# A change to a kernel

A Trainium2 kernel in Tile for eight cores. Each change is traced through the code before it is run; then its result is given, and at the end why.

## The reference

~~~python
import numpy as np
import jax
import jax.numpy as jnp
def _softmax(x, axis=-1):
    return jax.nn.softmax(x, axis=axis)
def _gelu(x):
    return jax.nn.gelu(x, approximate=True)
def _silu(x):
    return jax.nn.silu(x)
def _sigmoid(x):
    return jax.nn.sigmoid(x)
def _layernorm(x, axis=-1, eps=1e-05):
    m = jnp.mean(x, axis=axis, keepdims=True)
    v = jnp.var(x, axis=axis, keepdims=True)
    return (x - m) / jnp.sqrt(v + eps)
def _scatter_add(tgt, idx, src, axis=0):
    return tgt.at[idx].add(src)
def _segment_sum(src, seg, n):
    return jax.ops.segment_sum(src, seg, n)
kernel_name = 'mk_prb_d1_jaxref_r8_0e9f28'
def setup_float32(seed: int=0):
    np.random.seed(seed)
    _w = jnp.asarray
    def _L0_attn_setup():
        import jax, jax.numpy as jnp
        import numpy as np
        N_EMBD = 128
        N_HEAD = 16
        HEAD_DIM = N_EMBD // N_HEAD
        LATENT_DIM = N_EMBD // 2
        B, T = (4, 256)
        key = jax.random.key(0)
        ks = jax.random.split(key, 5)
        def init(k, fan_in, fan_out):
            bound = 1.0 / np.sqrt(fan_in)
            return jax.random.uniform(k, (fan_in, fan_out), jnp.float32, -bound, bound)
        return {'x': jax.random.normal(ks[0], (B, T, N_EMBD), jnp.float32), 'Wc_down': init(ks[1], N_EMBD, LATENT_DIM), 'Wq_up': init(ks[2], LATENT_DIM, N_EMBD), 'Wkv_up': init(ks[3], LATENT_DIM, 2 * HEAD_DIM), 'Wc_proj': init(ks[4], N_EMBD, N_EMBD)}
    _L0_attn_in = _L0_attn_setup()
    def _L0_ffn_setup():
        import jax, jax.numpy as jnp
        import numpy as np
        B, S, D = (2, 256, 128)
        E, K, DFF = (8, 2, 4 * 128)
        EPS_GATE = 1e-08
        EPS_LN = 1e-05
        key = jax.random.key(0)
        ks = jax.random.split(key, 4)
        scaled = lambda k, shape, fan: jax.random.normal(k, shape, jnp.float32) / np.sqrt(fan).astype(np.float32)
        return {'x': jax.random.normal(ks[0], (B, S, D), jnp.float32), 'Wg': scaled(ks[1], (D, E), D), 'bg': jnp.zeros((E,), jnp.float32), 'W1': scaled(ks[2], (E, D, DFF), D), 'b1': jnp.zeros((E, DFF), jnp.float32), 'W2': scaled(ks[3], (E, DFF, D), DFF), 'b2': jnp.zeros((E, D), jnp.float32), 'gamma': jnp.ones((D,), jnp.float32), 'beta': jnp.zeros((D,), jnp.float32)}
    _L0_ffn_in = _L0_ffn_setup()
    _d = {'L0_attn_x': _L0_attn_in['x'], 'L0_attn_Wc_down': _L0_attn_in['Wc_down'], 'L0_attn_Wq_up': _L0_attn_in['Wq_up'], 'L0_attn_Wkv_up': _L0_attn_in['Wkv_up'], 'L0_attn_Wc_proj': _L0_attn_in['Wc_proj'], 'L0_ffn_Wg': _L0_ffn_in['Wg'], 'L0_ffn_bg': _L0_ffn_in['bg'], 'L0_ffn_W1': _L0_ffn_in['W1'], 'L0_ffn_b1': _L0_ffn_in['b1'], 'L0_ffn_W2': _L0_ffn_in['W2'], 'L0_ffn_b2': _L0_ffn_in['b2'], 'L0_ffn_gamma': _L0_ffn_in['gamma'], 'L0_ffn_beta': _L0_ffn_in['beta']}
    _x0 = _d['L0_attn_x']
    _d['L0_attn_x'] = jax.random.normal(jax.random.fold_in(jax.random.key(0), 1), (16, 512, 128), dtype=_x0.dtype)
    del _x0
    return _d
def reference_float32(L0_attn_x, L0_attn_Wc_down, L0_attn_Wq_up, L0_attn_Wkv_up, L0_attn_Wc_proj, L0_ffn_Wg, L0_ffn_bg, L0_ffn_W1, L0_ffn_b1, L0_ffn_W2, L0_ffn_b2, L0_ffn_gamma, L0_ffn_beta):
    def _L0_attn_ref(x, Wc_down, Wq_up, Wkv_up, Wc_proj):
        import jax, jax.numpy as jnp
        import numpy as np
        N_EMBD = 128
        N_HEAD = 16
        HEAD_DIM = N_EMBD // N_HEAD
        LATENT_DIM = N_EMBD // 2
        B, T = (4, 256)
        Bsz, Tlen, C = x.shape
        latent = x @ Wc_down
        q = (latent @ Wq_up).reshape(Bsz, Tlen, N_HEAD, HEAD_DIM)
        kv = latent @ Wkv_up
        k, v = (kv[..., :HEAD_DIM], kv[..., HEAD_DIM:])
        scale = 1.0 / np.sqrt(HEAD_DIM)
        att = jnp.einsum('bthd,bsd->bhts', q, k) * scale
        causal = jnp.tril(jnp.ones((Tlen, Tlen), dtype=bool))
        att = jnp.where(causal[None, None], att, -jnp.inf)
        att = jax.nn.softmax(att, axis=-1)
        y = jnp.einsum('bhts,bsd->bthd', att, v).reshape(Bsz, Tlen, C)
        return y @ Wc_proj
    def _L0_ffn_ref(x, Wg, bg, W1, b1, W2, b2, gamma, beta):
        import jax, jax.numpy as jnp
        import numpy as np
        B, S, D = (2, 256, 128)
        E, K, DFF = (8, 2, 4 * 128)
        EPS_GATE = 1e-08
        EPS_LN = 1e-05
        b, s, d = x.shape
        xf = x.reshape(-1, d)
        T = xf.shape[0]
        num_experts = Wg.shape[1]
        logits = xf @ Wg + bg
        w = jax.nn.softmax(logits, axis=-1)
        top_w, top_idx = jax.lax.top_k(w, K)
        top_w = top_w / (top_w.sum(axis=-1, keepdims=True) + EPS_GATE)
        cw = jnp.zeros((T, num_experts), xf.dtype).at[jnp.arange(T)[:, None], top_idx].add(top_w)
        out = jnp.zeros_like(xf)
        for e in range(num_experts):
            h = jax.nn.gelu(xf @ W1[e] + b1[e], approximate=False)
            y = h @ W2[e] + b2[e]
            out = out + cw[:, e:e + 1] * y
        mu = out.mean(axis=-1, keepdims=True)
        var = out.var(axis=-1, keepdims=True)
        out = (out - mu) / jnp.sqrt(var + EPS_LN) * gamma + beta
        return out.reshape(b, s, d)
    x = L0_attn_x
    xn = _layernorm(x, axis=-1)
    x = x + _L0_attn_ref(xn, L0_attn_Wc_down, L0_attn_Wq_up, L0_attn_Wkv_up, L0_attn_Wc_proj) + _L0_ffn_ref(xn, L0_ffn_Wg, L0_ffn_bg, L0_ffn_W1, L0_ffn_b1, L0_ffn_W2, L0_ffn_b2, L0_ffn_gamma, L0_ffn_beta)
    return x
_drawn_inputs = setup_float32
def setup_float32(seed=0):
    import zlib
    import numpy as np
    out = dict(_drawn_inputs(seed))
    spreads = {'L0_ffn_bg': (0.0, 0.435),
     'L0_ffn_b1': (0.0, 0.8),
     'L0_ffn_b2': (0.0, 0.605),
     'L0_ffn_gamma': (1.0, 0.6),
     'L0_ffn_beta': (0.0, 0.8)}
    factors = {'L0_attn_Wc_down': 3.915,
     'L0_attn_Wq_up': 8.0,
     'L0_attn_Wkv_up': 3.992,
     'L0_attn_Wc_proj': 3.981}
    for name, (base, spread) in spreads.items():
        noise = np.random.default_rng([zlib.crc32(name.encode()), seed]).standard_normal(out[name].shape)
        drawn = base * np.exp(spread * noise) if base else spread * noise
        out[name] = jnp.asarray(drawn.astype(out[name].dtype))
    for name, factor in factors.items():
        out[name] = (out[name] * factor).astype(out[name].dtype)
    return out
def setup_inputs():
    return {k: jnp.asarray(v).astype(jnp.bfloat16) for k, v in setup_float32(0).items()}
def reference(**inputs):
    out = reference_float32(**{k: v.astype(jnp.float32) for k, v in inputs.items()})
    return jax.tree.map(lambda v: v.astype(jnp.bfloat16), out)
~~~

## The kernel

This version passes the check below. Parts that the changes do not touch are left out, as marked.

~~~python
import numpy as np
import ml_dtypes
import concourse.bass as bass
import concourse.tile as tile
from concourse import mybir
F32 = mybir.dt.float32
BF = mybir.dt.bfloat16
F16 = mybir.dt.float16
ACTF = mybir.ActivationFunctionType
ALU = mybir.AluOpType
AX = mybir.AxisListType
NB = 2
# ... lines 13 to 18 stand in the diff
MANUAL = {mybir.EngineType.PE, mybir.EngineType.Activation, mybir.EngineType.DVE}
def _consts(nc):
    ident = np.eye(128, dtype=np.float16)
    p = np.arange(128)
    r = np.arange(32)
    em = np.zeros((128, 4, 128), np.float32)
    for a in range(4):
# ... lines 26 to 36 stand in the diff
    wx = np.zeros((4, 8, 128), np.float32)
    for a in range(4):
        ind[a] = np.tile(t // 32 == a, 8)
        dm[p % 32 == 28 + a, :] = np.where(t // 32 > a, -BIG, 0.0)[None, :]
        wx[a, 0:2, p % 32 == 28 + a] = BIG
        for i in range(3):
            wx[a, 2 + 2 * i:4 + 2 * i, p % 32 == 24 + i] = -1.0
# ... lines 44 to 58 stand in the diff
            tc.psum_pool(name="ps", bufs=1) as ps:
        x_sb = ap.tile([128, NTB, 128], BF, name="x_sb")
        xv = x_d.rearrange("b (i p) c -> p (b i) c", p=128)
        for h in range(4):
            (nc.sync if h % 2 == 0 else nc.scalar).dma_start(out=x_sb[:, 2 * h:2 * h + 2, :], in_=xv[:, 2 * h:2 * h + 2, :])
# ... lines 64 to 70 stand in the diff
        nc.scalar.activation(out=warm[:], in_=warm[:], func=ACTF.Gelu)
        def load(name, shape, dt, src):
            t = wp.tile(shape, dt, name=name)
            nc.sync.dma_start(out=t[:], in_=src)
# ... lines 75 to 83 stand in the diff
        latT = ap.tile([68, NB, 512], F16, name="latT")
        nc.sync.dma_start(out=latT[64:68].rearrange("p b t -> p (b t)"), in_=d_ind[:, :])
        wall = wp.tile([68, 8, 4, 32], BF, name="wall")
        nc.gpsimd.memset(wall[0:64], 0.0)
        nc.sync.dma_start(out=wall[64:68].rearrange("p x j r -> p x (j r)"), in_=d_wx[:, :].rearrange("p (x r) -> p x r", x=8))
        wqv = wq[:].rearrange("p (j i d) -> p j i d", j=4, i=4)
        nc.gpsimd.tensor_copy(out=wall[0:64, 0, :, 0:24].rearrange("p j (i d) -> p j i d", i=3), in_=wqv[:, :, 0:3, :])
        nc.gpsimd.tensor_copy(out=wall[0:64, 1, :, 0:8], in_=wqv[:, :, 3, :])
# ... lines 92 to 108 stand in the diff
        m_all = ap.tile([128, NTB, 160], F16, name="m_all")
        nc.gpsimd.memset(m_all[:], 0.0)
        vaug = ap.tile([128, NTB, 16], F16, name="vaug")
        nc.gpsimd.memset(vaug[:], 1.0)
        with tc.manual_schedule(engines=MANUAL):
            def rstd_of(var_ap, n, tag):
# ... lines 115 to 121 stand in the diff
            qx = ap.tile([128, 2, NB, 512], F16, name="qx")
            km = ap.tile([128, NB, 3, 512], F16, name="km")
            kd = ap.tile([128, NB, 3, 512], F16, name="kd")
            wav = wall[:].rearrange("p x j r -> p x (j r)")
            stats = []
            def big():
                return ps.tile([128, 2, 512], F32, tag="a", bufs=2, name="big")
            for b in range(NB):
                st = kp.tile([128, 4, 6], F32, tag="st")
                mv = kp.tile([128, 4, 2], F32, tag="mv")
                for i in range(4):
                    nc.vector.bn_stats(out=st[:, i, :], in_=x_sb[:, 4 * b + i, :])
                for i in range(4):
                    nc.vector.bn_aggr(out=mv[:, i, :], in_=st[:, i, :])
# ... lines 136 to 138 left out
                tp = ps.tile([128, 4, 128], F16, tag="sm", bufs=1, name="tp")
# ... lines 140 to 145 left out
                lp = ps.tile([64, 512], F32, tag="sm", bufs=1, name="lp")
# ... lines 147 to 157 left out
                vp = ps.tile([128, 4, 8], F32, tag="sm", bufs=1, name="vp")
# ... lines 159 to 176 left out
            b1h = ap.tile([32, 128], F16, name="b1h")
            b1T = ap.tile([128, 32], F32, name="b1T")
            def b1_job():
                nc.vector.tensor_copy(out=b1h[:], in_=b1r[:])
                b1p = ps.tile([128, 32], F16, tag="sm", bufs=1, name="b1p")
                nc.tensor.transpose(out=b1p[:], in_=b1h[:], identity=ident[0:32, 0:32])
                nc.vector.tensor_copy(out=b1T[:], in_=b1p[:])
# ... lines 184 to 186 left out
            ixf = ap.tile([128, NTB, 2], F32, name="ixf")
            pe8 = ap.tile([128, NTB, 8], F32, name="pe8")
            th = ap.tile([128, NTB, 8], F32, name="th")
            sm = ap.tile([128, NTB], F32, name="sm")
# ... lines 191 to 201 stand in the diff
                for t in range(NTB):
                    nc.tensor.matmul(gp[:, t, :], lhsT=xT[:, t, :], rhs=wg[:], start=(t == 0), stop=(t == NTB - 1),
                                     skip_group_check=True)
                nc.vector.tensor_tensor(out=lg[:], in0=gp[:], in1=bgb[:, None, :].broadcast_to([128, NTB, 8]), op=ALU.add)
            gate_steps.append(gate_0)
# ... lines 207 to 209 left out
            gate_steps.append(gate_1)
            def gate_2():
                nc.vector.tensor_copy(out=ixf[:], in_=ix8[:, :, 0:2])
            gate_steps.append(gate_2)
            def gate_3():
                nc.vector.tensor_tensor(out=pe8[:], in0=mx8[:], in1=mx8[:, :, 0:1].broadcast_to([128, NTB, 8]), op=ALU.subtract)
            gate_steps.append(gate_3)
            def gate_4():
                nc.scalar.activation(out=th[:], in_=pe8[:], func=ACTF.Tanh, scale=0.5)
            gate_steps.append(gate_4)
            def gate_5():
                nc.vector.tensor_scalar(out=pe8[:], in0=th[:], scalar1=-1.0, scalar2=1.0, op0=ALU.mult, op1=ALU.add)
            gate_steps.append(gate_5)
            def gate_6():
                nc.vector.reciprocal(out=pe8[:], in_=pe8[:])
            gate_steps.append(gate_6)
            def gate_7():
                nc.vector.scalar_tensor_tensor(out=pe8[:], in0=th[:], scalar=1.0, in1=pe8[:], op0=ALU.add, op1=ALU.mult)
            gate_steps.append(gate_7)
            def gate_8():
                nc.vector.tensor_reduce(out=sm[:], in_=pe8[:], axis=AX.X, op=ALU.add)
            gate_steps.append(gate_8)
            def gate_9():
                nc.vector.reciprocal(out=rsm[:], in_=sm[:])
            gate_steps.append(gate_9)
            def gate_10():
                nc.vector.tensor_tensor(out=w12[:], in0=pe8[:, :, 0:2], in1=rsm[:, :, None].broadcast_to([128, NTB, 2]), op=ALU.mult)
            gate_steps.append(gate_10)
            def gate_11():
                nc.vector.tensor_reduce(out=den[:], in_=w12[:], axis=AX.X, op=ALU.add)
            gate_steps.append(gate_11)
            def gate_12():
                nc.vector.tensor_scalar(out=den[:], in0=den[:], scalar1=1e-8, scalar2=None, op0=ALU.add)
            gate_steps.append(gate_12)
            def gate_13():
                nc.vector.reciprocal(out=den[:], in_=den[:])
            gate_steps.append(gate_13)
# ... lines 247 to 276 stand in the diff
            tq = proj(0, (0, 1))
            nc.scalar.copy(out=qx[:, :, 0, :], in_=tq[:])
# ... lines 279 to 284 left out
            tk = proj(0, (4, 6))
            nc.scalar.copy(out=km[:, 0, 1:3, :], in_=tk[:])
# ... lines 287 to 327 stand in the diff
                    nc.vector.bn_stats(out=st[:, t, :], in_=acc[:, t, :])
                for t in range(NTB):
                    nc.vector.bn_aggr(out=mv[:, t, :], in_=st[:, t, :])
                rs = rstd_of(mv[:, :, 1], NTB, "f")
                for t in range(NTB):
                    nc.vector.tensor_scalar(out=acc[:, t, :], in0=acc[:, t, :], scalar1=mv[:, t, 0:1],
                                            scalar2=rs[:, t:t + 1], op0=ALU.subtract, op1=ALU.mult)
                nc.gpsimd.tensor_tensor(out=acc[:], in0=acc[:], in1=gam[:, None, :].broadcast_to([128, NTB, 128]), op=ALU.mult)
                nc.gpsimd.tensor_tensor(out=acc[:], in0=acc[:], in1=xb[:], op=ALU.add)
            osb = [ap.tile([128, NB, 128], BF, name=f"osb{n}") for n in range(NT)]
            every = [ap.tile([128, 8, NB, 128], BF, name=f"every{n}") for n in range(NT)]
            out_v = out.rearrange("(r b) (i p) c -> i p r b c", r=8, p=128)
            n_out = [0] * NT
            yT_all = ap.tile([128, NTB, 128], F16, name="yT_all")
# ... lines 342 to 390 left out
                mp = ps.tile([128, 2, 128], F16, tag="sm", bufs=1, name="mp")
# ... lines 392 to 396 left out
            def s2_parts(b, tb, sb, J0, q2, P):
# ... lines 398 to 414 left out
                def fin():
                    nc.scalar.activation(out=P[:, sb, 4 * J0:4 * J0 + 8, :].rearrange("p (j i) t -> p j i t", j=2), in_=ts, func=ACTF.Exp,
                                         scale=float(1.0 / np.sqrt(8.0)))
# ... lines 418 to 422 left out
            def fin_a(b, tb, ya):
                rl = kp.tile([128, 16], F32, tag="rl", name="rl")
                nc.vector.reciprocal(out=rl[:], in_=ya[:, :, 8])
                yn = kp.tile([128, 16, 8], F16, tag="yn", name="yn")
                nc.vector.tensor_tensor(out=yn[:], in0=ya[:, :, 0:8], in1=rl[:, :, None].broadcast_to([128, 16, 8]), op=ALU.mult)
                return yn
            def fin_b(b, tb, yn):
                yt_p = ps.tile([128, 128], F16, tag="sm", bufs=1, name="yt_p")
                nc.tensor.transpose(out=yt_p[:], in_=yn[:].rearrange("p a b -> p (a b)"), identity=ident[:])
                nc.vector.tensor_copy(out=yT_all[:, 4 * b + tb, :], in_=yt_p[:])
            def out_job(g):
                op = ps.tile([128, 128], F32, tag="sm", bufs=1, name="op")
                nc.tensor.matmul(op[:], lhsT=yT_all[:, g, :], rhs=wpj[:], start=True, stop=True)
                b, tb = divmod(g, NT)
                nc.vector.tensor_tensor(out=osb[tb][:, b, :], in0=op[:], in1=acc[:, g, :], op=ALU.add)
                n_out[tb] += 1
                if n_out[tb] == NB:
                    cc.remote_dma_broadcast_einops(every[tb][:].rearrange("p r b c -> p r (b c)"), osb[tb][:].rearrange("p b c -> p (b c)"),
                                                   remote_sem=cc.sems[tb], repeat="R p f -> S p R f")
# ... lines 442 to 456 stand in the diff
                for n, (b, tb) in enumerate(steps):
                    for i0 in {3: (0, 3, 1, 2), 2: (0, 3, 1, 2), 1: (0, 2), 0: (0,)}[tb]:
                        for J0 in (0, 2):
# ... lines 460 to 468 stand in the diff
                pvq = list(range(len(steps)))
                fin_pending, outs_q = [], []
                mq = list(range(len(steps)))
                b1_parts = list(finish_b1_steps)
                sm_free = 0.0
                norm_at = None
                def use(pe, eng, durs, bufs, ready=0.0):
                    idx = sorted(range(len(bufs)), key=lambda i: bufs[i])[:len(durs)]
                    st = max(T["PE"], ready, bufs[idx[-1]])
                    T["PE"] = st + pe
                    for i, d in zip(idx, durs):
                        T[eng] = max(T[eng], T["PE"] + 0.1) + d
                        bufs[i] = T[eng] + 0.1
                    return T[eng]
                while s1q or hq or yq or s2q or pvq or fin_pending or outs_q or norm_at is None:
                    pe = T["PE"]
                    d1, d2 = sorted(D)[:2]
                    a1 = min(A)
                    cand = []
                    s2_ok = bool(s2q) and s2q[0][0] in q2_at and not hq and s2q[0][0] <= pvq[0] + 1
# ... lines 489 to 499 stand in the diff
                        cand.append((max(pe, s1_end[mq[0]], sm_free), -1.0, "m"))
                    if pvq and pvq[0] in ex_end:
                        cand.append((max(pe, ex_end[pvq[0]], sm_free), -2.0, "pv"))
                    if fin_pending:
# ... lines 504 to 511 stand in the diff
                        x1 = x2 = None
                        if s1q and s2_ok and max(d2, s2_at) <= max(pe, st) + 0.35:
                            x1, x2 = s1q[0], s2q[0]
                            if x1[2] == x2[2]:
                                if len(s2q) > 1 and s2q[1][:2] == x2[:2]:
                                    x2 = s2q[1]
                                elif len(s1q) > 1 and s1q[1][:2] == x1[:2]:
                                    x1 = s1q[1]
                        elif name == "s1":
# ... lines 521 to 524 left out
                        if x1:
                            b, tb = steps[x1[0]]
                            while b == 1 and b1_parts:
# ... lines 528 to 539 left out
                        if x1:
                            dd = 0.6 if steps[x1[0]][1] != 2 else 0.47
                            e = use(pt, "DVE", (dd, dd), D)
# ... lines 543 to 546 left out
                            if b1_parts and T["DVE"] > 2.0:
                                b1_parts.pop(0)()
                                T["PE"] += 0.5
                                T["DVE"] = max(T["DVE"], T["PE"]) + 1.0
                        if x2:
                            e = use(pt, "ACT", (0.92,), A, q2_at[x2[0]]) + 0.1
                            s2_left[x2[0]] -= 1
# ... lines 554 to 569 stand in the diff
                        q2s[n] = m_job(*steps[n])
                        T["PE"] = st + 0.2
                        T["DVE"] = max(T["DVE"], T["PE"] + 0.1) + 0.25
                        sm_free = q2_at[n] = T["DVE"] + 0.1
                    elif name == "pv":
                        n = pvq.pop(0)
                        b, tb = steps[n]
                        ya = ps.tile([128, 16, 9], F32, tag="sm", bufs=1, name="ya")
                        for sb in range(tb + 1):
                            pv_job(b, tb, sb, Ps[n], ya)
                        T["PE"] = st + 0.1 + 0.45 * (tb + 1)
                        yn = fin_a(b, tb, ya)
                        T["DVE"] = max(T["DVE"], T["PE"] + 0.1) + 0.45
                        sm_free = T["DVE"] + 0.1
                        fin_pending.append((T["DVE"] + 0.1, b, tb, yn))
                    elif name == "fin":
                        _, b, tb, yn = fin_pending.pop(0)
# ... lines 587 to 591 left out
                    elif name == "out":
                        _, g = outs_q.pop(0)
# ... lines 594 to 597 left out
            with tc.collective(replica_groups=[list(range(8))], shared_outs=[e[:] for e in every], sems=NT) as cc:
                nc.gpsimd.tensor_tensor(out=xb[:], in0=x_sb[:], in1=bet[:, None, :].broadcast_to([128, NTB, 128]), op=ALU.add)
                schedule()
~~~

## The check

Each version is built for the chip and then run in the instruction-level simulator with its race detector on. The run must end, and the outputs must be finite and agree with the reference within bounds. A version can fail by a data race, a semaphore race, a deadlock, NaN or inf, wrong values, a read of memory that it has not written, or a refusal by the build. The simulator fills memory that was never written with NaN and refuses most reads of bytes that still belong to an earlier tile. Tile gives a tile its slot at its first write; tiles of one tag take their slots in the order in which the code first writes them, while other ready work may be reordered; a deadlock over slots is found when the kernel is built.

## Change 1, to the kernel above

~~~diff
--- before.py
+++ after.py
@@ -13,6 +13,7 @@
 NT = 4
 NTB = NB * NT
 NE = 8
+NT256 = 15
 def input_shard_spec():
     return {"L0_attn_x": (("core_a", "core_b", "hbm"), None, None)}
 BIG = 59904.0
@@ -26,11 +27,16 @@
         em[p, a, 32 * a + p % 32] = 1.0
     tri1 = np.where(r[None, :] > (p % 32)[:, None], -1e30, 0.0)
     tri2 = np.where(r[None, :] < (p % 32)[:, None], -1e30, 0.0)
-    big = np.concatenate([em.reshape(128, -1), tri1, tri2], 1)
-    pm = np.zeros((128, 16), np.float32)
-    pm[:, 6:14] = np.arange(8)[None, :]
-    pm[:, 14] = -0.5
-    pm[:, 15] = np.e
+    pm = np.zeros((128, 112), np.float32)
+    pm[:, 0:8] = np.arange(8)
+    pm[:, 8] = -0.5
+    pm[:, 16:24] = 256.0 * np.arange(8)
+    pm[:, 24:88] = 256.0 * np.tril(np.ones((8, 8)), -1).reshape(1, 64)
+    pm[:, 88:112] = 256.0 * np.arange(24)
+    low = np.triu(np.ones((128, 128)), 1)
+    iota = np.tile(np.arange(NT256 * 8, dtype=np.float16), (128, 1))
+    tok = (p[:, None] + 128 * np.arange(8)[None, :]).astype(np.float16)
+    big = np.concatenate([em.reshape(128, -1), tri1, tri2, low], 1)
     t = np.arange(128)
     ind = np.zeros((4, 1024), np.float16)
     dm = np.zeros((128, 128), np.float16)
@@ -44,15 +50,16 @@
             for c in range(4):
                 if a > c:
                     wx[a, 3 + 2 * i, p % 32 == 28 + c] = -BIG
-    return (nc.inline_tensor(np.concatenate([ident, dm], 1), name="c_ih"),
+    return (nc.inline_tensor(np.concatenate([ident, dm, iota, tok], 1), name="c_ih"),
             nc.inline_tensor(big.astype(ml_dtypes.bfloat16), name="c_big"),
             nc.inline_tensor(pm, name="c_pm"),
             nc.inline_tensor(ind, name="c_ind"),
-            nc.inline_tensor(wx.astype(ml_dtypes.bfloat16).reshape(4, 1024), name="c_wx"))
+            nc.inline_tensor(wx.astype(ml_dtypes.bfloat16).reshape(4, 1024), name="c_wx"),
+            nc.inline_tensor(np.ones((1, 1024), np.float16), name="c_one"))
 def kernel(tc, ins, outs):
     nc = tc.nc
     out = outs[0]
-    d_ih, d_big, d_pm, d_ind, d_wx = _consts(nc)
+    d_ih, d_big, d_pm, d_ind, d_wx, d_one = _consts(nc)
     x_d = ins["L0_attn_x"]
     with tc.sbuf_pool(name="w", bufs=1) as wp, tc.sbuf_pool(name="act", bufs=1) as ap, \
             tc.sbuf_pool(name="work", bufs=3) as kp, tc.sbuf_pool(name="pp", bufs=2) as pp, \
@@ -64,7 +71,7 @@
         wz = wp.tile([128, 512], BF, name="wz")
         nc.vector.memset(wz[:], 0.0)
         wps = ps.tile([128, 512], F32, tag="sm", bufs=1, name="wps")
-        for i in range(10):
+        for i in range(12):
             nc.tensor.matmul(wps[:], lhsT=wz[:, 0:128], rhs=wz[:], start=True, stop=True)
         warm = wp.tile([128, 1], F32, name="warm")
         nc.vector.memset(warm[:], 0.0)
@@ -75,9 +82,9 @@
             return t
         def row_bc(name, n):
             return ins[name].rearrange("(o e) -> o e", o=1).broadcast_to([128, n])
-        pm = load("pm", [128, 16], F32, d_pm[:, :])
-        cih = load("cih", [128, 2, 128], F16, d_ih[:, :].rearrange("p (a b) -> p a b", a=2))
-        ident, dm = cih[:, 0], cih[:, 1]
+        pm = load("pm", [128, 112], F32, d_pm[:, :])
+        cih = load("cih", [128, 384], F16, d_ih[:, :])
+        ident, dm, iota, tok = cih[:, 0:128], cih[:, 128:256], cih[:, 256:376], cih[:, 376:384]
         wc = load("wc", [128, 64], BF, ins["L0_attn_Wc_down"][:, :])
         wkv = load("wkv", [64, 16], BF, ins["L0_attn_Wkv_up"][:, :])
         wq = load("wq", [64, 128], BF, ins["L0_attn_Wq_up"][:, :])
@@ -92,17 +99,27 @@
         for i in range(3):
             for v in range(2):
                 nc.gpsimd.tensor_copy(out=wall[0:64, 2 + 2 * i + v, :, 8 * i:8 * i + 8], in_=wkv[:, None, 0:8].broadcast_to([64, 4, 8]))
-        cbig = load("cbig", [128, 576], BF, d_big[:, :])
+        cbig = load("cbig", [128, 704], BF, d_big[:, :])
         em = cbig[:, 0:512].rearrange("p (a t) -> p a t", a=4)
-        tri1, tri2 = cbig[:, 512:544], cbig[:, 544:576]
-        b1r = load("b1r", [32, 128], BF, ins["L0_ffn_b1"].rearrange("e (k p) -> (e k) p", p=128))
+        tri1, tri2, low = cbig[:, 512:544], cbig[:, 544:576], cbig[:, 576:704]
         wg = load("wg", [128, 8], BF, ins["L0_ffn_Wg"][:, :])
         bgb = load("bgb", [128, 8], BF, row_bc("L0_ffn_bg", 8))
-        w1s, w2s = [], []
-        for q in range(4):
-            w1s.append(load(f"w1_{q}", [128, 2, 512], BF, ins["L0_ffn_W1"][2 * q:2 * q + 2].rearrange("e c f -> c e f")))
-            w2s.append(load(f"w2_{q}", [128, 2, 4, 128], BF, ins["L0_ffn_W2"][2 * q:2 * q + 2].rearrange("e (k p) c -> p e k c", p=128)))
+        w1 = wp.tile([128, NE, 512], BF, name="w1")
+        w1b = wp.tile([128, NE, 512], BF, name="w1b")
+        w1h = wp.tile([128, NE, 512], F16, name="w1h")
+        w2 = wp.tile([128, NE, 4, 128], BF, name="w2")
+        nc.gpsimd.memset(w1b[96:128], 0.0)
+        for q in range(2):
+            e4 = slice(4 * q, 4 * q + 4)
+            nc.sync.dma_start(out=w1[0:127, e4], in_=ins["L0_ffn_W1"][e4, 0:127].rearrange("e c f -> c e f"))
+            nc.sync.dma_start(out=w1[127:128, e4], in_=ins["L0_ffn_b1"][e4].rearrange("(o e) f -> o e f", o=1))
+            nc.sync.dma_start(out=w1b[0:127, e4], in_=ins["L0_ffn_W1"][e4, 127:128].rearrange("e o f -> o e f").broadcast_to([127, 4, 512]))
+        for q in range(2):
+            e4 = slice(4 * q, 4 * q + 4)
+            nc.sync.dma_start(out=w2[:, e4], in_=ins["L0_ffn_W2"][e4].rearrange("e (k p) c -> p e k c", p=128))
         b2 = load("b2", [8, 128], BF, ins["L0_ffn_b2"][:, :])
+        ones = wp.tile([128, 128], BF, name="ones")
+        nc.gpsimd.memset(ones[:], 1.0)
         wpj = load("wpj", [128, 128], BF, ins["L0_attn_Wc_proj"][:, :])
         gam = load("gam", [128, 128], BF, row_bc("L0_ffn_gamma", 128))
         bet = load("bet", [128, 128], BF, row_bc("L0_ffn_beta", 128))
@@ -115,7 +132,7 @@
                 t = kp.tile([128, n], F32, tag="ve" + tag, name="ve" + tag)
                 nc.vector.tensor_scalar(out=t[:], in0=var_ap, scalar1=1e-5, scalar2=None, op0=ALU.add)
                 r = kp.tile([128, n], F32, tag="rs" + tag, name="rs" + tag)
-                nc.gpsimd.tensor_tensor(out=r[:], in0=t[:], in1=pm[:, 14:15].broadcast_to([128, n]), op=ALU.pow)
+                nc.gpsimd.tensor_tensor(out=r[:], in0=t[:], in1=pm[:, 8:9].broadcast_to([128, n]), op=ALU.pow)
                 return r
             xn = ap.tile([128, NTB, 128], F16, name="xn")
             xT = ap.tile([128, NTB, 128], F16, name="xT")
@@ -191,11 +208,37 @@
             rsm = ap.tile([128, NTB], F32, name="rsm")
             w12 = ap.tile([128, NTB, 2], F32, name="w12")
             den = ap.tile([128, NTB], F32, name="den")
-            cw = ap.tile([128, NTB, 8], F32, name="cw")
-            oh = ap.tile([128, NTB, 8], F32, name="oh")
-            io8 = pm[:, None, 6:14].broadcast_to([128, NTB, 8])
-            cwh = ap.tile([128, NTB, 8], F16, name="cwh")
-            cwT = ap.tile([8, NTB, 128], F16, name="cwT")
+            U16 = mybir.dt.uint16
+            I32 = mybir.dt.int32
+            o12 = ap.tile([128, 2, NTB, 8], BF, name="o12")
+            mm = ap.tile([128, NTB, 8], BF, name="mm")
+            rks = ap.tile([128, NTB + 1, 8], F32, name="rks")
+            c64 = ap.tile([128, 8, 8], F32, name="c64")
+            tl = ap.tile([128, 8], F32, name="tl")
+            base = ap.tile([128, 8], F32, name="base")
+            cums = ap.tile([128, 8], F32, name="cums")
+            c24 = ap.tile([1, NT256, 8], F32, name="c24")
+            enf = ap.tile([1, NT256], F32, name="enf")
+            eni = ap.tile([1, NT256], I32, name="eni")
+            rb = ap.tile([128, NTB, 8], F32, name="rb")
+            pr = ap.tile([128, 2, NTB, 8], F32, name="pr")
+            pos = ap.tile([128, 16], F32, name="pos")
+            posi = ap.tile([128, 16], I32, name="posi")
+            hli = ap.tile([128, 3, 16], I32, name="hli")
+            hl = ap.tile([128, 3, 16], F16, name="hl")
+            oa = ap.tile([128, 16, 32], F16, name="oa")
+            ob = ap.tile([128, 16, 120], F16, name="ob")
+            tix = ap.tile([128, 240], U16, name="tix")
+            cix = ap.tile([128, 132], U16, name="cix")
+            nc.gpsimd.memset(cix[:], 0)
+            las = ap.tile([32, 120], F16, name="las")
+            selc = ap.tile([128, 8, 8, 16], F16, name="selc")
+            nc.gpsimd.tensor_copy(out=selc[:], in_=ident.rearrange("p (c r) -> p c r", c=8)[:, :, None, :].broadcast_to([128, 8, 8, 16]))
+            xg = ap.tile([128, NT256, 256], F16, name="xg")
+            ysl = ap.tile([128, NT256 + 1, 256], F16, name="ysl")
+            nc.gpsimd.memset(ysl[:, NT256], 0.0)
+            yg = ap.tile([128, 2064], F16, name="yg")
+            held = {}
             gate_steps = []
             def gate_0():
                 gp = ps.tile([128, NTB, 8], F32, tag="sm", bufs=1, name="gp")
@@ -247,30 +290,97 @@
             def gate_14():
                 nc.vector.tensor_tensor(out=w12[:], in0=w12[:], in1=den[:, :, None].broadcast_to([128, NTB, 2]), op=ALU.mult)
             gate_steps.append(gate_14)
-            def gate_15():
-                nc.vector.tensor_tensor(out=cw[:], in0=ixf[:, :, 0:1].broadcast_to([128, NTB, 8]), in1=io8, op=ALU.is_equal)
-            gate_steps.append(gate_15)
-            def gate_16():
-                nc.vector.tensor_tensor(out=cw[:], in0=cw[:], in1=w12[:, :, 0:1].broadcast_to([128, NTB, 8]), op=ALU.mult)
-            gate_steps.append(gate_16)
-            def gate_17():
-                nc.vector.tensor_tensor(out=oh[:], in0=ixf[:, :, 1:2].broadcast_to([128, NTB, 8]), in1=io8, op=ALU.is_equal)
-            gate_steps.append(gate_17)
-            def gate_18():
-                nc.vector.tensor_tensor(out=oh[:], in0=oh[:], in1=w12[:, :, 1:2].broadcast_to([128, NTB, 8]), op=ALU.mult)
-            gate_steps.append(gate_18)
-            def gate_19():
-                nc.vector.tensor_tensor(out=cw[:], in0=cw[:], in1=oh[:], op=ALU.add)
-            gate_steps.append(gate_19)
-            def gate_20():
-                nc.vector.tensor_copy(out=cwh[:], in_=cw[:])
-            gate_steps.append(gate_20)
-            def gate_21():
-                cwt_p = ps.tile([8, NTB, 128], F16, tag="sm", bufs=1, name="cwt_p")
+            def d_onehot():
+                nc.vector.tensor_tensor(out=o12[:], in0=ixf[:].rearrange("p g k -> p k g")[:, :, :, None].broadcast_to([128, 2, NTB, 8]),
+                                        in1=pm[:, None, None, 0:8].broadcast_to([128, 2, NTB, 8]), op=ALU.is_equal)
+            def d_m():
+                nc.vector.tensor_tensor(out=mm[:], in0=o12[:, 0], in1=o12[:, 1], op=ALU.add)
+            def d_rank():
+                rk = ps.tile([128, NTB + 1, 8], F32, tag="sm", bufs=1, name="rk")
+                for g in range(NTB):
+                    nc.tensor.matmul(rk[:, NTB, :], lhsT=ones[:], rhs=mm[:, g, :], start=(g == 0), stop=False, skip_group_check=True)
+                nc.tensor.matmul(rk[:, 0:NTB, :], lhsT=low, rhs=mm[:], start=False, stop=False, skip_group_check=True)
+                for g in range(NTB - 1):
+                    nc.tensor.matmul(rk[:, g + 1:NTB, :], lhsT=ones[:], rhs=mm[:, g:g + 1, :].broadcast_to([128, NTB - 1 - g, 8]),
+                                     start=False, stop=(g == NTB - 2), skip_group_check=True)
+                nc.vector.tensor_copy(out=rks[:], in_=rk[:])
+            def d_cmp():
+                nc.vector.tensor_tensor(out=c64[:], in0=rks[:, NTB, :, None].broadcast_to([128, 8, 8]), in1=pm[:, None, 16:24].broadcast_to([128, 8, 8]), op=ALU.is_gt)
+            def d_tiles():
+                nc.vector.tensor_reduce(out=tl[:], in_=c64[:], axis=AX.X, op=ALU.add)
+            def d_base0():
+                nc.vector.tensor_tensor(out=c64[:], in0=tl[:, None, :].broadcast_to([128, 8, 8]), in1=pm[:, 24:88].rearrange("p (a b) -> p a b", a=8), op=ALU.mult)
+            def d_base():
+                nc.vector.tensor_reduce(out=base[:], in_=c64[:], axis=AX.X, op=ALU.add)
+            def d_cums():
+                nc.vector.scalar_tensor_tensor(out=cums[:], in0=tl[:], scalar=256.0, in1=base[:], op0=ALU.mult, op1=ALU.add)
+            def d_rb():
+                nc.vector.tensor_tensor(out=rb[:], in0=rks[:, 0:NTB, :], in1=base[:, None, :].broadcast_to([128, NTB, 8]), op=ALU.add)
+            def d_pr():
+                nc.vector.tensor_tensor(out=pr[:], in0=o12[:], in1=rb[:, None].broadcast_to([128, 2, NTB, 8]), op=ALU.mult)
+            def d_pos():
+                nc.vector.tensor_reduce(out=pos[:], in_=pr[:].rearrange("p k g e -> p (k g) e"), axis=AX.X, op=ALU.add)
+            def d_posi():
+                nc.vector.tensor_copy(out=posi[:], in_=pos[:])
+            def d_hl():
+                nc.vector.tensor_scalar(out=hli[:, 0], in0=posi[:], scalar1=5, scalar2=None, op0=ALU.logical_shift_right)
+                nc.vector.tensor_scalar(out=hli[:, 1], in0=posi[:], scalar1=31, scalar2=None, op0=ALU.bitwise_and)
+                nc.vector.tensor_scalar(out=hli[:, 2], in0=posi[:], scalar1=4064, scalar2=None, op0=ALU.bitwise_and)
+            def d_hlf():
+                nc.vector.tensor_copy(out=hl[:], in_=hli[:])
+            def d_ob():
+                io = iota[:, None, :].broadcast_to([128, 8, 120])
+                nc.vector.tensor_tensor(out=ob[:, 8:16], in0=hl[:, 0, 8:16, None].broadcast_to([128, 8, 120]), in1=io, op=ALU.is_equal)
+                nc.vector.tensor_tensor(out=ob[:, 0:8], in0=hl[:, 0, 0:8, None].broadcast_to([128, 8, 120]), in1=io, op=ALU.is_equal)
+            def d_oa():
+                nc.vector.tensor_tensor(out=oa[:], in0=hl[:, 1, :, None].broadcast_to([128, 16, 32]), in1=iota[:, None, 0:32].broadcast_to([128, 16, 32]), op=ALU.is_equal)
+            def d_oat():
+                v = oa[:].rearrange("p (k g) r -> p k g r", k=2)
+                nc.vector.tensor_tensor(out=v, in0=v, in1=tok[:, None, :, None].broadcast_to([128, 2, 8, 32]), op=ALU.mult)
+            def d_list():
+                la = ps.tile([32, 120], F32, tag="sm", bufs=1, name="la")
+                for n in range(16):
+                    nc.tensor.matmul(la[:], lhsT=oa[:, n, :], rhs=ob[:, n, :], start=(n == 0), stop=(n == 15))
+                nc.vector.tensor_copy(out=las[:], in_=la[:])
+                lt = ps.tile([128, 2, 120], F32, tag="sm", bufs=1, name="lt")
+                for j in range(2):
+                    nc.tensor.matmul(lt[:, j, :], lhsT=selc[0:32, j].rearrange("p a b -> p (a b)"), rhs=las[:], start=(j == 0), stop=(j == 1), skip_group_check=True)
+                nc.vector.tensor_copy(out=tix[:].rearrange("p (h j) -> p j h", j=2), in_=lt[:])
+                nc.sync.dma_start(out=xT[127:128].rearrange("p a b -> p (a b)"), in_=d_one[:, :])
+                for c in range(4):
+                    nc.gpsimd.indirect_copy(xg[:].rearrange("p a b -> p (a b)")[:, 960 * c:960 * c + 960], xT[:].rearrange("p a b -> p (a b)"),
+                                            tix[:, 60 * c:60 * c + 60], i_know_this_is_slow=True)
+            def d_w1(q):
+                e4 = slice(4 * q, 4 * q + 4)
+                nc.vector.tensor_tensor(out=w1h[:, e4], in0=w1[:, e4], in1=w1b[:, e4], op=ALU.subtract)
+            def d_en():
+                nc.vector.tensor_tensor(out=c24[:], in0=cums[0:1, None, :].broadcast_to([1, NT256, 8]), in1=pm[0:1, 88:88 + NT256, None].broadcast_to([1, NT256, 8]), op=ALU.is_le)
+                nc.vector.tensor_reduce(out=enf[:], in_=c24[:], axis=AX.X, op=ALU.add)
+                nc.vector.tensor_scalar(out=eni[:], in0=enf[:], scalar1=7.0, scalar2=None, op0=ALU.min)
+            def d_cix():
+                ct = ps.tile([128, 8, 16], F32, tag="sm", bufs=1, name="ct")
+                for c in range(8):
+                    for v in (1, 2):
+                        nc.tensor.matmul(ct[:, c, :], lhsT=selc[:, c].rearrange("p a b -> p (a b)"), rhs=hl[:, v, :],
+                                         start=(c == 0 and v == 1), stop=(v == 2), skip_group_check=True)
+                nc.vector.tensor_copy(out=cix[:, 0:128].rearrange("p (n c) -> p c n", c=8), in_=ct[:])
+            cwf = ap.tile([128, 2, NTB, 8], F32, name="cwf")
+            cwh = ap.tile([128, NTB, 8], F16, name="cwh")
+            cwT = ap.tile([8, NTB, 128], F16, name="cwT")
+            def c_cw():
+                nc.vector.tensor_tensor(out=cwf[:], in0=o12[:], in1=w12[:].rearrange("p g k -> p k g")[:, :, :, None].broadcast_to([128, 2, NTB, 8]), op=ALU.mult)
+            def c_sum():
+                nc.vector.tensor_tensor(out=cwh[:], in0=cwf[:, 0], in1=cwf[:, 1], op=ALU.add)
+            def c_t():
+                cp = ps.tile([8, NTB, 128], F16, tag="sm", bufs=1, name="cp")
                 for t in range(NTB):
-                    nc.tensor.transpose(out=cwt_p[:, t, :], in_=cwh[:, t, :], identity=ident[:])
-                nc.vector.tensor_copy(out=cwT[:], in_=cwt_p[:])
-            gate_steps.append(gate_21)
+                    nc.tensor.transpose(out=cp[:, t, :], in_=cwh[:, t, :], identity=ident[:])
+                nc.scalar.copy(out=cwT[:], in_=cp[:])
+            gate_steps = [(gate_2, .1), (d_onehot, .2), (d_m, .15), (d_rank, .4), (d_cmp, .15), (d_tiles, .15), (d_base0, .15), (d_base, .15),
+                          (d_rb, .15), (d_pr, .2), (d_pos, .2), (d_posi, .1), (d_hl, .3), (d_hlf, .15), (d_ob, 2.2), (d_oa, .6), (d_oat, .6),
+                          (d_list, .5), (d_cums, .15), (d_en, .5), (lambda: d_w1(0), 2.2), (lambda: d_w1(1), 2.2)]
+            late_steps = [(d_cix, .3), (gate_3, .15), (gate_4, .1), (gate_5, .15), (gate_6, .5), (gate_7, .15), (gate_8, .15), (gate_9, .15), (gate_10, .15),
+                          (gate_11, .15), (gate_12, .15), (gate_13, .15), (gate_14, .15), (c_cw, .2), (c_sum, .15), (c_t, .1)]
             xn_b(0)
             lat_b(0)
             xn_b(1)
@@ -287,41 +397,52 @@
             for i in (1, 2):
                 kd_of(0, i)
             vproj(0)
-            b1_job()
-            gate_steps = gate_steps[2:]
             acc = ap.tile([128, NTB, 128], F32, name="acc")
-            hTs = {}
             xb = ap.tile([128, NTB, 128], F32, name="xb")
-            def ffn_h(e, k):
-                if k == 0:
-                    hTs[e] = kp.tile([128, 4, NB, 512], BF, tag="hT", bufs=4, name="hT")
-                hp = big()
-                for b in range(NB):
-                    nc.tensor.matmul(hp[:, b, :], lhsT=w1s[e // 2][:, e % 2, 128 * k:128 * k + 128], rhs=xT[:, 4 * b:4 * b + 4, :],
-                                     start=True, stop=True)
-                nc.scalar.activation(out=hTs[e][:, k], in_=hp[:], func=ACTF.Gelu, bias=b1T[:, 4 * e + k:4 * e + k + 1])
-            tms = {}
-            def ffn_y(e, h):
-                hT = hTs[e]
-                yp = ps.tile([128, NT, 128], F32, tag="d", bufs=3, name="yp")
-                for t in range(NT):
-                    for k in range(4):
-                        nc.tensor.matmul(yp[:, t, :], lhsT=hT[:, k, h, 128 * t:128 * t + 128], rhs=w2s[e // 2][:, e % 2, k, :],
-                                         start=(t == 0 and k == 0), stop=(t == NT - 1 and k == 3), skip_group_check=True)
-                g = slice(NT * h, NT * h + NT)
-                cwb = cw[:, g, e:e + 1].broadcast_to([128, NT, 128])
-                if e == 0:
-                    nc.vector.tensor_tensor(out=acc[:, g], in0=yp[:], in1=cwb, op=ALU.mult)
-                else:
-                    tm = kp.tile([128, NT, 128], F32, tag="tm", bufs=3, name="tm")
-                    nc.vector.tensor_tensor(out=tm[:], in0=yp[:], in1=cwb, op=ALU.mult)
-                    nc.gpsimd.tensor_tensor(out=acc[:, g], in0=acc[:, g], in1=tm[:], op=ALU.add)
+            t12 = ap.tile([128, 2, NTB, 128], F32, name="t12")
+            regs = []
+            def ffn_regs():
+                _, v = nc.values_load_multi_w_load_instructions(
+                    eni[0:1, 0:NT256], engines=[mybir.EngineType.PE], min_val=0, max_val=NE - 1,
+                    skip_runtime_bounds_check_because="a count of experts 0..8 clamped to 7 when it is written")
+                regs.extend(v)
+            def ffn_a(n):
+                hp = big().rearrange("p a b -> p (a b)")
+                for k in range(4):
+                    nc.tensor.matmul(hp[:, 256 * k:256 * k + 256], lhsT=w1h[:, bass.ds(regs[n], 1), 128 * k:128 * k + 128].rearrange("p a b -> p (a b)"),
+                                     rhs=xg[:, n, :], start=(k % 2 == 0), stop=(k % 2 == 1), skip_group_check=True)
+                hT = kp.tile([128, 4, 256], BF, tag="hT", bufs=4, name="hT")
+                nc.scalar.activation(out=hT[:].rearrange("p k t -> p (k t)"), in_=hp, func=ACTF.Gelu)
+                held[("h", n)] = hT
+            def ffn_b(n):
+                hT = held.pop(("h", n))
+                if n % 2 == 0:
+                    held["y"] = ps.tile([128, 2, 256], F32, tag="d", bufs=3, name="yp")
+                yp = held["y"]
+                for k in range(4):
+                    nc.tensor.matmul(yp[:, n % 2, :], lhsT=w2[:, bass.ds(regs[n], 1), k, :].rearrange("p a b -> p (a b)"), rhs=hT[:, k, :],
+                                     start=(n % 2 == 0 and k == 0), stop=(k == 3), skip_group_check=True)
+                if n % 2 == 1:
+                    nc.scalar.copy(out=ysl[:, n - 1:n + 1, :], in_=yp[:])
+                elif n == NT256 - 1:
+                    nc.scalar.copy(out=ysl[:, n, :], in_=yp[:, 0])
+            def ffn_gather():
+                for (c0, c1) in ((0, 48), (48, 96), (96, 129)):
+                    nc.gpsimd.indirect_copy(yg[:, 16 * c0:16 * c1], ysl[:, 0:NT256].rearrange("p a b -> p (a b)"), cix[:, c0:c1], i_know_this_is_slow=True)
             def ffn_end():
+                yt = ps.tile([128, 2, NTB, 128], F16, tag="a", bufs=2, name="yt")
+                for k in range(2):
+                    for t in range(NTB):
+                        nc.tensor.transpose(out=yt[:, k, t, :], in_=yg[:, 1024 * k + 128 * t:1024 * k + 128 * t + 128], identity=ident[:])
                 bp = big().rearrange("p a (t c) -> p (a t) c", c=128)
                 for t in range(NTB):
-                    nc.tensor.matmul(bp[:, t, :], lhsT=cwT[:, t, :], rhs=b2[:], start=(t % 4 == 0), stop=(t % 4 == 3),
-                                     skip_group_check=True)
-                nc.vector.tensor_tensor(out=acc[:], in0=acc[:], in1=bp, op=ALU.add)
+                    nc.tensor.matmul(bp[:, t, :], lhsT=cwT[:, t, :], rhs=b2[:], start=(t % 4 == 0), stop=(t % 4 == 3), skip_group_check=True)
+                for t in range(NTB):
+                    nc.scalar.activation(out=t12[:, 0, t, :], in_=yt[:, 0, t, :], func=ACTF.Copy, scale=w12[:, t, 0:1])
+                nc.vector.tensor_tensor(out=t12[:, 1], in0=yt[:, 1], in1=w12[:, :, 1:2].broadcast_to([128, NTB, 128]), op=ALU.mult)
+                nc.vector.tensor_tensor(out=t12[:, 1], in0=t12[:, 1], in1=bp, op=ALU.add)
+                nc.gpsimd.tensor_tensor(out=acc[:], in0=t12[:, 0], in1=t12[:, 1], op=ALU.add)
+            def ffn_norm():
                 st = kp.tile([128, NTB, 6], F32, tag="st8", bufs=1)
                 mv = kp.tile([128, NTB, 2], F32, tag="mv8", bufs=1)
                 for t in range(NTB):
@@ -442,15 +563,24 @@
                     cc.wait_inc(cc.sems[tb], 16, acquire=[every[tb][:]])
                     for b in range(NB):
                         nc.sync.dma_start(out=out_v[tb, :, :, b], in_=every[tb][:, :, b])
-            gs = list(gate_steps)
+            gs, ls = list(gate_steps), list(late_steps)
             T = {"PE": 0.0, "ACT": 0.0, "DVE": 0.0}
             marks = {}
+            def step(q):
+                f, t = q.pop(0)
+                f()
+                T["DVE"] += t + 0.05
+                if f is d_list:
+                    T["PE"] = max(T["PE"], T["DVE"] - 0.8) + 1.2
+                    T["DVE"] = max(T["DVE"], T["PE"] + 0.7)
+                    marks["gather"] = T["DVE"] + 2.0
             def between():
                 if gs:
-                    gs.pop(0)()
-                    T["DVE"] += 0.15
+                    step(gs)
                     if not gs:
-                        marks["gate"] = T["DVE"] + 0.5
+                        ffn_regs()
+                elif ls:
+                    step(ls)
             def schedule():
                 steps = [(b, tb) for tb in (3, 2, 1, 0) for b in range(NB)]
                 s1q = []
@@ -460,9 +590,9 @@
                             s1q.append((n, i0, J0))
                 left = {n: sum(1 for q in s1q if q[0] == n) for n in range(len(steps))}
                 D, A = [0.0] * 3, [0.0] * 2
-                hq = [(e, k) for e in range(NE) for k in range(4)]
-                yq = [(e, h) for e in range(NE) for h in range(NB)]
+                hq, yq = list(range(NT256)), list(range(NT256))
                 h_end, s1_end, q2s, q2_at = {}, {}, {}, {}
+                yg_at = end_at = None
                 s2q = [(n, sb, J0) for n, (b, tb) in enumerate(steps) for sb in range(tb + 1) for J0 in (0, 2)]
                 s2_left = {n: 2 * (tb + 1) for n, (b, tb) in enumerate(steps)}
                 ex_end, Ps = {}, {}
@@ -489,11 +619,14 @@
                     s2_at = max(pe, a1, q2_at[s2q[0][0]]) if s2_ok else 0.0
                     if s1q:
                         cand.append((max(pe, d2), T["DVE"], "s1"))
-                    if hq and hq[0][0] <= yq[0][0] + 3:
-                        cand.append((max(pe, a1), T["ACT"], "h"))
-                    if yq and (yq[0][0], 3) in h_end and "gate" in marks:
-                        pass
-                        cand.append((max(pe, d1, h_end[(yq[0][0], 3)], marks["gate"]), T["DVE"] - 2.0, "y"))
+                    if hq and not gs and hq[0] <= yq[0] + 2:
+                        cand.append((max(pe, a1, marks["gather"] + 1.6 * (256 * hq[0] // 960)), T["ACT"], "h"))
+                    if yq and yq[0] in h_end:
+                        cand.append((max(pe, d1, h_end[yq[0]]), T["ACT"] - 1.0, "y"))
+                    if yg_at is not None and end_at is None:
+                        cand.append((max(pe, sorted(A)[1], yg_at), -1.0, "end"))
+                    if end_at is not None and norm_at is None:
+                        cand.append((max(pe, end_at), -1.0, "norm"))
                     if s2_ok:
                         cand.append((s2_at, T["ACT"], "s2"))
                     if mq and mq[0] in s1_end:
@@ -504,8 +637,6 @@
                         cand.append((max(pe, fin_pending[0][0], sm_free), -3.0, "fin"))
                     if outs_q and norm_at is not None:
                         cand.append((max(pe, outs_q[0][0], norm_at, sm_free), -3.0, "out"))
-                    if not yq and norm_at is None:
-                        cand.append((max(pe, a1), -1.0, "end"))
                     lo = min(c[0] for c in cand)
                     st, _, name = min((c for c in cand if c[0] <= lo + 0.15), key=lambda c: c[1])
                     if name in ("s1", "s2"):
@@ -554,16 +685,30 @@
                             if s2_left[x2[0]] == 0:
                                 ex_end[x2[0]] = e
                     elif name == "h":
-                        e, k = hq.pop(0)
-                        ffn_h(e, k)
-                        h_end[(e, k)] = use(0.65, "ACT", (1.0,), A)
+                        n = hq.pop(0)
+                        ffn_a(n)
+                        h_end[n] = use(0.75, "ACT", (1.0,), A) + 0.1
                     elif name == "y":
-                        e, h = yq.pop(0)
-                        ffn_y(e, h)
-                        use(1.3, "DVE", (0.6,), D, h_end[(e, 3)])
+                        n = yq.pop(0)
+                        ffn_b(n)
+                        T["PE"] = st + 0.75
+                        if n % 2 or not yq:
+                            use(0.0, "ACT", (0.5,), D)
+                        if not yq:
+                            while ls:
+                                between()
+                            ffn_gather()
+                            yg_at = T["ACT"] + 5.5
                     elif name == "end":
                         ffn_end()
-                        use(0.5, "DVE", (5.6,), A)
+                        T["PE"] = st + 2.0
+                        T["ACT"] = max(T["ACT"], T["PE"]) + 1.4
+                        T["DVE"] = max(T["DVE"], T["PE"]) + 2.4
+                        A[0] = A[1] = T["DVE"]
+                        end_at = T["DVE"] + 2.4
+                    elif name == "norm":
+                        ffn_norm()
+                        T["DVE"] = max(T["DVE"], end_at) + 6.0
                         norm_at = T["DVE"] + 4.6
                     elif name == "m":
                         n = mq.pop(0)
~~~

### Trace

1. Inventory, in diff order.
- `NT256 = 15` is added.
- Constants: `pm` becomes [128,112], `cih` [128,384], `cbig` [128,704], and `c_one` is new.
- Warm-up runs 12 matmuls instead of 10.
- Weights: `w1`, `w1b`, `w1h`, `w2` and `ones` replace `w1s`, `w2s` and `b1r`.
- `rstd_of` reads `pm[:, 8:9]`.
- New routing tiles appear, with `xg`, `ysl` and `yg`.
- The dense gate steps 15 to 21 become `d_*` steps (PSUM tag "sm"), plus `late_steps`.
- The FFN becomes `ffn_regs/ffn_a/ffn_b/ffn_gather/ffn_end/ffn_norm` (tags "a" and "d").
- `schedule` gets matching queues and marks.

2. Constants. `cih` holds 128+128+120+8 = 384 columns, and the slices 0:128, 128:256, 256:376, 376:384 fit. `cbig` holds 512+32+32+128 = 704. In `pm`, column 8 is -0.5, 16:24 holds 256·j, 24:88 the 64 triangular entries, and 88:103 the tile starts. `pm[:, 15]` loses `np.e`; no printed line reads it, and the hidden lines cannot be judged.

3. Are 15 tiles enough? 2048 assignments in tiles of 256, with up to 255 padding in each of 8 experts, total at most 2048+2040 = 4088. Rounded down to whole tiles that is 15, so slots end at 3839. `pos >> 5` is at most 119, which matches 120 iota columns.

4. Rank in PSUM. The first matmul on `rk[:, 8, :]` has `start=True`. It clears the bits of the whole bank, as the Trainium skill's PSUM page states. `rk[:, 0:8, :]` with `low` and `start=False` therefore overwrites. For g=0 the next loop adds `mm[:,0]` to blocks 1..7; for g=3 to blocks 4..7; for g=6 only to block 7. `low[p,m]` is 1 for m>p, so the result is an exclusive rank. A token picks two different experts, so `mm` counts it once per expert.

5. Bases and experts. `c64 = count > 256·j`, summed, gives the ceiling. `base[a]` sums 256·tl[b] for b<a. `cums` is the end of each expert's range. Tile n gets the number of `cums <= 256n`, clamped to 7. An expert with no tiles has `cums == base` and is skipped correctly. Unused tiles get expert 7 and token 0, which are finite.

6. Token list. `oa` one-hots the low five bits, multiplied by `tok` (at most 1023, exact in F16). `la[r,h]` becomes the token of slot 32h+r. `selc[0:32, j]` replicates row 16j+r into every 16-partition group, and `tix` column 2h+j receives it. That is index 16·(2h+j)+r = 32h+16j+r. Empty slots hold 0, so every index is in range. The second `lt` matmul has `start=False`, but its columns' bits were cleared by j=0.

7. Inverse list. `ct[:, c, n]` adds the `hl` rows 1 and 2, hence pos = low + (pos & 4064). Multiples of 32 up to 3808 are exact in F16. `cix` column 8n+c at row r describes assignment 128n+16c+r, the order in which `ffn_end` reads `yg`. The last `ffn_gather` chunk reads column 128, which the memset of `cix` zeroed; 129·16 = 2064 is the width of `yg`.

8. `xT[127:128]` is overwritten with ones. Does a later reader need the old row? `gate_0` reads `xT`, and the new list starts at `gate_2`. The old code dropped two steps with `gate_steps[2:]`, so `gate_0` and `gate_1` had been issued before. Those calls lie in left-out lines, and so does the latent projection. Tile orders the DMA behind earlier accesses of `xT`, and the gathers behind the DMA.

9. The weight trick. A normalized row sums to about zero, so channel 127 equals minus the others, and `w1 - w1b` over rows 0..126 carries it. Row 127 of `w1` is b1, and row 127 of `w1b` is 0 from `memset(w1b[96:128])`. The DMA to rows 0:127 follows that memset in code. F16 rounding leaves a row sum of a few thousandths against weights near 0.09, which is small.

10. FFN PSUM. `hp` spans two banks: k=0 and k=2 start, k=1 and k=3 land on cleared columns of the same bank. In `yp`, n even starts with k=0 and n odd never starts; its columns 256:512 were cleared, so k=0 overwrites and k=1..3 add. n=14 has no partner, and the `elif` copies `yp[:, 0]`. All 15 tiles of `ysl` are written before the gather reads `0:NT256`.

11. Does `yp`, held between an even and an odd n, deadlock tag "d"? Three slots exist. The `use(pt, "DVE", (dd, dd), D)` line shows two for an s1 pair, released by DVE work independent of the odd tile. One plus two fits with slots taken from the free ones. Tag "hT" has at most three live tiles (`hq[0] <= yq[0] + 2`) in four slots.

12. `ffn_end`. `yt` is 4096 bytes and `bp` 4096, two banks each, in the two slots of "a"; other users of "a" have already been given readers. Each transpose group of 128 F16 columns starts aligned. The DVE operations each have a single PSUM operand. The ACT copies use `w12[:, t, 0:1]` as a per-partition scale. Pool touches only SBUF in the add that first writes all of `acc`; `ffn_norm` reads it afterwards.

13. Dynamic weights. `eni` is I32 on partition 0, written by DVE, and `ffn_regs` runs once `gs` is empty. All h jobs require `not gs`, so `regs` is filled first. The matmuls pair F16 with F16 and BF with BF. The register load's ordering rests on Tile's tracking of its SBUF read.

14. Schedule exits. `while ls: between()` issues `d_cix`, `gate_14` and `c_t` before `ffn_gather`; "end" follows `yg_at`, and "norm" follows `end_at`. `marks["gather"]` is set when `d_list` is popped, before any h. The lines that call `between()` are left out; 44 s1 items exist against 22 gate steps.

15. Space. Growth is about 16 KiB of weights, 20 KiB of `xg/ysl/yg`, 8 KiB of `t12`, and roughly 11 KiB of small tiles. `hT` shrinks by 24 KiB and `tm` leaves with 6 KiB. The net is about 25 KiB; a full total cannot be formed from the printed lines. PSUM stays at 4+1+3 banks.

16. Weighing. Index algebra, accumulation bits, first writes and slots all close. The riskiest new access is the register-selected weight read, closed by `if not gs: ffn_regs()` together with `hq and not gs`. Residual doubt lies in builder limits on `indirect_copy` and on 15 live registers, about which the Trainium skill does not say. The forecast is that the version passes.

Verdict before the run: it passes the check (chance of passing: 74 in 100).

### Result

The version passed the check.

## Why change 1 passed

A near version gave wrong values:

~~~text
AssertionError: relative error 5.575544e-01 > 2e-2
assert 0.5575543500667363 < 0.02
~~~

From that version to this one:

~~~diff
--- before.py
+++ after.py
@@ -133,5 +133,5 @@
                 nc.vector.tensor_scalar(out=t[:], in0=var_ap, scalar1=1e-5, scalar2=None, op0=ALU.add)
                 r = kp.tile([128, n], F32, tag="rs" + tag, name="rs" + tag)
-                nc.gpsimd.tensor_tensor(out=r[:], in0=t[:], in1=pm[:, 14:15].broadcast_to([128, n]), op=ALU.pow)
+                nc.gpsimd.tensor_tensor(out=r[:], in0=t[:], in1=pm[:, 8:9].broadcast_to([128, n]), op=ALU.pow)
                 return r
             xn = ap.tile([128, NTB, 128], F16, name="xn")
~~~

The riskiest point is the relocated constant. The change rebuilds `pm` as 112 columns and puts the exponent of the inverse square root at `pm[:, 8] = -0.5`. The only printed reader of that exponent is `rstd_of`, which must move with it: `in1=pm[:, 8:9].broadcast_to([128, n]), op=ALU.pow` gives (var + 1e-5) to the power -0.5.

The near version kept `pm[:, 14:15]`. Column 14 is still inside the tile and is loaded, but in the new table columns 9 to 15 stay at the zero of `np.zeros((128, 112), np.float32)`. Any positive number to the power 0 is 1, so every call returns a scale of 1: a finite, initialized, ordered value that nothing can flag except the comparison, hence `relative error 5.575544e-01 > 2e-2`. In `ffn_norm` the expert sum is then centred but not divided by its deviation. The input norm would be affected too if it uses `rstd_of`; its call is left out. The split between the two is not run.

In the kernel before the change, `pm[:, 14] = -0.5` protected the same reader. The deciding rule comes from the code: the column read must hold the value written for that use.

The routing, PSUM groups and gathers are closed by the code as well: padding to whole tiles needs at most 2048 + 8·255 = 4088 slots, which is at most 15 whole tiles, or 3840 slots.

The trace in hindsight. The forecast was right. Step 1 noted that `rstd_of` reads `pm[:, 8:9]`, and step 2 that column 8 is -0.5; together they hold the deciding fact, but no step joined them or listed what the old column 14 now contains, and step 16 named the register-selected weights as the riskiest access instead.

Steps 8 and 14 rested on left-out lines for the earlier gate calls and for the callers of `between()` that empty `gs`; the one printed call, under `while ls:`, runs only after the last "y" job. Step 11 took the tag of the s1 tiles from the scheduler's `D` list, a guess, since their allocation is not printed. Step 15 could form no full space total.

The pass settles, for the build and simulator, the doubts about space, `indirect_copy` and 15 live registers; behaviour on a chip is not run.

To carry over. When a change repacks a table of constants, list each old column's readers and check what the new table holds at the index each one reads: a stale index inside the tile reads whatever the new table holds there, here a defined zero, and a zero exponent silently turned a normalization into a multiplication by 1.
